# A change to a kernel

A Trainium2 kernel in raw Bass. Each change is traced through the code before it is run; then its result is given, and at the end why.

## The inputs

From the reference program:

~~~python
kernel_name = 'mk_decoder_postln_d1_seqx_r8_9555d8'
~~~

The reference program's inputs, by name, type and shape:

~~~text
x: float32 [4, 256, 256]
ctx_2048: float32 [4, 64, 256]
mask_BxS2_bk0: bool [4, 64]
L0_attn_Wq: float32 [256, 256]
L0_attn_Wk: float32 [256, 256]
L0_attn_Wv: float32 [256, 256]
L0_attn_Wo: float32 [256, 256]
L0_attn_gate: float32 [1, 16, 1, 1]
L0_xattn_norm_w: float32 [256]
L0_xattn_wq: float32 [256, 256]
L0_xattn_wk: float32 [256, 256]
L0_xattn_wv: float32 [256, 256]
L0_xattn_wo: float32 [256, 256]
L0_xattn_wg: float32 [256, 256]
L0_ffn_gate_w: float32 [64, 256]
L0_ffn_wg: float32 [64, 256, 96]
L0_ffn_wu: float32 [64, 256, 96]
L0_ffn_wd: float32 [64, 96, 256]
~~~

## The kernel

This version passes the check below. Parts that the changes do not touch are left out, as marked.

~~~python
from contextlib import ExitStack
import concourse.bass as bass
from concourse import mybir
import numpy as np
ALU = mybir.AluOpType
ACT = mybir.ActivationFunctionType
F32 = mybir.dt.float32
BF16 = mybir.dt.bfloat16
I32 = mybir.dt.int32
U8 = mybir.dt.uint8
AX = mybir.AxisListType
B, T, D = 4, 256, 256
P = 128
NT, NC = T // P, D // P
NH, HD = 16, 16
HC = NH // NC
HV = HD + 1
VW = 32
HG = P // VW
MEM = 64
E, TOPK, INNER, CAP = 64, 8, 96, 64
PAIRS = E // 2
RING = 7
LATE = 12
LATE_GRP = 4
MID = 12
GU_W, WD_W = 2 * 2 * NC * INNER, 2 * D
ROW = D + E + 1
NTOK = B * T
TILES = NTOK // P
ROWS = NTOK + CAP
SLOTS = E * CAP
GRING = 10
YRING = 6
CHAINS = 3
NEG = -1.0e30
PARTS_Q = (0, 1, 2, 0, 1, 0)
PARTS_K = (0, 0, 0, 1, 1, 2)
SPLIT_ROWS = 6 * HD
GRP = 8
W_NAMES = ("q", "k", "v", "o", "xq", "xg", "xo", "xk", "xv")
CONST = {}
# ... lines 43 to 48 left out
CONST_W = _at
PARAM_W = NH + NC
def build(nc, x_tok, x_feat, weights, router, params, ctx_feat, mask_row, mask_col, consts,
          wgu, wd, out):
    with ExitStack() as ctx:
        def sb(name, shape, dt=F32):
            return ctx.enter_context(nc.sbuf_tensor(name, shape, dt))
        def ps(name, shape, dt=F32):
            return ctx.enter_context(nc.psum_tensor(name, shape, dt))
# ... lines 58 to 60 left out
        def carve(shape, dt=F32, of="early"):
            home, pairs = (early, LATE) if of == "early" else (middle, MID)
            n = int(np.prod(shape)) * (1 if dt == F32 else 2) // (1 if dt == F32 else 4)
            v = home[:, taken[of]:taken[of] + n]
            taken[of] += n
            assert taken[of] <= pairs * (GU_W + WD_W)
            names = " ".join("abcdef"[:len(shape)])
            v = v if dt == F32 else v.bitcast(dt)
            return v.rearrange(f"p ({names}) -> p {names}", **dict(zip("abcdef", shape)))
# ... lines 70 to 111 left out
        xq_f = carve([NC, T], of="middle")
# ... lines 113 to 116 left out
        mbias = sb("mbias", [1, B, HC, MEM], BF16)
        ones_row = sb("ones_row", [1, P], BF16)
        xk_f = carve([NC, B, MEM], of="middle")
        xk_blk = carve([NC, HC, MEM], of="middle")
        xv_m = carve([B, NH, HD], of="middle")
        xv_blk = carve([B, NH // 2, 2, HD], of="middle")
        xmax = sb("xmax", [P, NT, NH])
        xp = sb("xp", [P, NT, NH, MEM])
        xp_t = sb("xp_t", [P, NT, NH // 2, P])
        sgate = carve([NT, D], of="middle")
        rsum = sb("rsum", [P, NT, NH])
# ... lines 128 to 131 left out
        row = sb("row", [P, NT, ROW])
# ... lines 133 to 160 left out
        def gath(p):
            r = p % GRING
            return gath_a[:, r] if r < in_probs else gath_b[:, r - in_probs]
        hid_f = mix_a[:].rearrange("p t h d -> p (t h d)")[0:INNER, 0:2 * P].rearrange("p (g s) -> p g s", g=2)
        flat = xp_t[:].rearrange("p t j q -> p (t j q)")
        yw = flat[:, 0:YRING * D].rearrange("p (g d) -> p g d", g=YRING)
        xin = flat[:, YRING * D:(YRING + 2) * D].rearrange("p (g c s) -> p g c s", g=2, c=NC)
# ... lines 168 to 173 left out
        MID_FROM, MID_TO = RING + LATE, RING + LATE + MID
        def place(p):
            if RING <= p < RING + LATE:
                return late_gu[:, p - RING], late_wd[:, p - RING]
            if MID_FROM <= p < MID_TO:
                return mid_gu[:, p - MID_FROM], mid_wd[:, p - MID_FROM]
            r = p if p < RING else (p - LATE - MID) % RING
            return gu_sb[:, r], wd_sb[:, r]
        def late_count(g):
            return 32 * (min((g + 1) * LATE_GRP, LATE) - g * LATE_GRP)
        def loaded(p):
            if RING <= p < RING + LATE:
                g = (p - RING) // LATE_GRP
                return S["late"][g], late_count(g)
            if MID_FROM <= p < MID_TO:
                g = (p - MID_FROM) // LATE_GRP
                return S["late"][g], late_count(g) + 32 * (min((g + 1) * LATE_GRP, MID) - g * LATE_GRP)
            n = p if p < RING else p - LATE - MID
            return S["gu"][n % RING], 32 * (n // RING + 1)
        ACCS = 2 * CHAINS
        fin = early[:, 0:TILES * ACCS * D].rearrange("p (t f d) -> p t f d", t=TILES, f=ACCS)
# ... lines 195 to 198 left out
        fin_base = [32 * len(range(t, PAIRS - LATE - MID, RING)) if t < RING else 0 for t in range(TILES)]
        SA = ps("SA", [P, 1024])
        SB = ps("SB", [P, 1024])
        O = ps("O", [P, 2, 512])
        M = ps("M", [P, 2, 512])
        slot = (SA, SB)
        def work_of(t):
            return (M[:], SA[:].rearrange("p (a c) -> p a c", a=2))[t]
        def scores_of(t):
            return (O[:], SB[:].rearrange("p (a c) -> p a c", a=2))[t]
        def probs_of(g):
            return (probs, probs_more)[g % 4 // 2][:, g % 2]
        def by_feature(cols):
            return cols.rearrange("p (c t) -> p c t", c=NC)
        xin_d = nc.dram_tensor("xin_d", [SLOTS, ROW], F32, kind="Internal").ap()
        acc_d = [nc.dram_tensor(f"acc_d{c}", [2 * ROWS, D], F32, kind="Internal").ap() for c in range(CHAINS)]
        PER = dict(
            xf_in=16, xt_in=16, qk_mm=1, v_mm=1, rot=2, rope=2, v_ev=1, high=1, rest_r=1, mid=1, low=1,
            op_in=16 * 2 * SPLIT_ROWS // HD, fmin=1, fexp=1, feat=1, kfeat_mm=1, kfeat_ev=1,
            mem_mm=1, memory=1, lin_mm=1, s1_mm=GRP, s1_max=GRP, nmax_hi=1, nmax_lo=1, nmax_mm=1, nmax_rows=2, nmax_rows2=2,
            s2_mm=GRP, s2_exp=GRP, av_mm=GRP // 2, att_ev=2, att_mm=1, r_lin=2, r_att=2, mix=2, mixed=1, mixed_mm=1, mixed_ev=1, o_mm=1,
            res1=1, stats=4, mv=4, var=4, rstd=2, x1=2, x1_mm=1, x1_ev=1,
            xq_mm=1, xq_ev=1, gate_mm=1, gate_th=2, kblk=2, x_mm=2, xmax=2, xsub=2, xexp=2,
            xpt_mm=2, xpt_ev=2, xav_mm=2, rsum=NT + 2, rsum_mm=1, rsum_ev=1, xatt=1, xo_mm=1, ygate=1, res2=1,
            x2=2, x2_mm=1, x2_ev=1, lg_mm=1, lmax=1, lbias=1, eprob=2, top=2, tsum=1,
            trec=1, left=2, wraw=1, wrow=2, sel=1, sel_sum=1, pos_mm=1, pval=3, eight=2, idx_slot=1, keycol=2,
            row_out=16, slotted=16 * NT * TOPK,
        )
        S = {n: ctx.enter_context(nc.semaphore(n)) for n in PER}
        for n in ("consts", "wqk_in", "wv_in", "w_in", "par_in", "ctx_in", "gates", "setup", "zeroed", "first_key", "vzero",
                  "zero_out", "maskf", "mbias", "xk_mm", "xk_ev", "xv_mm", "xv_ev", "xv_blk", "k_rows", "fold", "fold_mm",
                  "idx_out", "gt_mm", "xin", "gu_mm", "htanh",
                  "hgate", "hid", "hid_mm", "hid_ev", "wd_mm", "yw", "fadd", "fpair", "fstat", "fmv", "fvar", "fshift",
                  "frstd", "fout", "stored", "passed"):
            S[n] = ctx.enter_context(nc.semaphore(n))
        S["gu"] = [ctx.enter_context(nc.semaphore(f"gu_in{r}")) for r in range(max(RING, TILES))]
        S["gath"] = [ctx.enter_context(nc.semaphore(f"gathered{r}")) for r in range(GRING)]
        S["late"] = [ctx.enter_context(nc.semaphore(f"late_in{r}")) for r in range(-(-LATE // LATE_GRP))]
        S["scat"] = [ctx.enter_context(nc.semaphore(f"scatter{c}")) for c in range(CHAINS)]
        SEEDED = dict(
            sync=("row_out", "op_in"), gpsimd=("low",), scalar=("eprob", "xexp"),
            vector=("x2", "feat", "nmax_lo", "ygate", "mix", "res1", "pval", "sel_sum"),
            tensor=("x_mm", "s2_mm", "av_mm", "lin_mm"))
        BASE = {n: 1 for names in SEEDED.values() for n in names}
        def seed(eng, names):
            for n in names:
                eng.sem_inc(S[n], 1)
        def need(eng, name, b, k=None):
            eng.wait_ge(S[name], b * PER[name] + (PER[name] if k is None else k) + BASE.get(name, 0))
            if eng is nc.sync:
                passed(eng, "passed")
        def prev(eng, name, b):
            eng.wait_ge(S[name], b * PER[name] + BASE[name])
            if eng is nc.sync:
                passed(eng, "passed")
        def passed(eng, which="passed"):
            eng.sem_inc(S[which], 1)
        def pipelined(iteration, last_batch):
            iteration(None, None, 0)
            iteration(0, None, 1)
            for a in range(1, B - 1):
                iteration(a, a - 1, a + 1)
            iteration(B - 1, B - 2, None)
            last_batch(B - 1)
        def load_pair(eng, p):
            gu_p, wd_p = place(p)
            sem, _ = loaded(p)
            eng.dma_start(gu_p, wgu[p]).then_inc(sem, 16)
            eng.dma_start(wd_p, wd[p]).then_inc(sem, 16)
        block = ctx.enter_context(nc.Block())
        @block.sync
        def _(sp):
# ... lines 271 to 280 left out
            def iteration(a, b, c):
# ... lines 282 to 306 left out
                if b is not None:
                    rows_out(b, row)
            def rows_out(b, rows):
                need(sp, "x2", b)
                sp.wait_ge(S["zero_out"], 16 * (1 + CHAINS))
                sp.dma_start(acc_d[0][0:2 * NTOK].rearrange("(b t p h) d -> b h p t d", t=NT, p=P, h=2)[b, 0],
                             rows[:, :, 0:D]).then_inc(S["row_out"], 16)
            def last_batch(b):
                need(sp, "res1", b)
                sp.dma_start(xt[:], x_tok[b + 1]).then_inc(S["xt_in"], 16)
                need(sp, "o_mm", b)
                for p in range(RING, RING + LATE):
                    load_pair(sp, p)
                rows_out(b, row_last)
# ... lines 321 to 329 left out
            def load_rows(p):
                sp.dma_start(gath(p), xin_d[p * P:(p + 1) * P]).then_inc(S["gath"][p % GRING], 16)
# ... lines 332 to 356 left out
        def _(pool):
# ... lines 358 to 362 left out
            nc.gpsimd.memset(vaug[:, :, :, HD:HV], 1.0).then_inc(S["setup"], 1)
            nc.gpsimd.memset(ones_row[:], 1.0).then_inc(S["setup"], 1)
            nc.gpsimd.memset(ones_sq[:], 1.0).then_inc(S["setup"], 1)
            nc.gpsimd.memset(sel_sum[:], 0.0).then_inc(S["setup"], 1)
# ... lines 367 to 389 left out
            def context_keys(b):
                prev(pool, "x_mm", b)
                for n in range(NC):
                    nc.gpsimd.tensor_tensor(
                        xk_blk[:, n], xk_f[:, n, bass.ds(b, 1), :].broadcast_to([P, HC, MEM]),
                        con[:, CONST["xhead_of_row"]].unsqueeze(2).broadcast_to([P, HC, MEM]), ALU.mult
                    ).then_inc(S["kblk"], 1)
            def into_slots(b, idx, rows, tiles, ranks=range(TOPK)):
                for t in tiles:
                    for k in ranks:
                        nc.gpsimd.indirect_dma_start(
                            xin_d, bass.IndirectOffsetOnAxis(ap=idx[:, t, k:k + 1], axis=0), rows[:, t, :], None,
                            bounds_check=SLOTS - 1, oob_is_err=False).then_inc(S["slotted"], 16)
            def rows_ready(b):
                if b == 0:
                    pool.wait_ge(S["zero_out"], 16 * (1 + CHAINS))
                need(pool, "idx_slot", b)
                need(pool, "wrow", b)
                need(pool, "x2", b)
                need(pool, "keycol", b, 1)
# ... lines 410 to 427 left out
            def norm_scale_of(b, t):
                need(pool, "mv", b, NT + t + 1)
                if t == 0:
                    need(pool, "x1", b)
                nc.gpsimd.tensor_scalar(rstd[:, t:t + 1], mv[:, t, 1:2], 1e-5, None, ALU.add).then_inc(S["var"], 1)
                need(pool, "var", b, 4 + t)
                nc.gpsimd.tensor_tensor(rstd[:, t:t + 1], rstd[:, t:t + 1], mhalf[:, 0:1], ALU.pow).then_inc(S["rstd"], 1)
# ... lines 435 to 451 left out
            def scatter(p):
                pool.wait_ge(S["idx_out"], p + 1)
                pool.wait_ge(S["yw"], p + 1)
                if p >= CHAINS:
                    pool.wait_ge(S["scat"][p % CHAINS], 16 * (p // CHAINS))
                nc.gpsimd.indirect_dma_start(acc_d[p % CHAINS], bass.IndirectOffsetOnAxis(ap=idx_out[:, p:p + 1], axis=0),
                                             yw[:, p % YRING, :], None, bounds_check=2 * ROWS - 1, oob_is_err=True,
                                             compute_op=ALU.add).then_inc(S["scat"][p % CHAINS], 16)
# ... lines 460 to 467 left out
        def _(act):
# ... lines 469 to 481 left out
            def setup():
                act.wait_ge(S["xk_mm"], 1)
                nc.scalar.activation(xk_f[:].rearrange("p c b m -> p (c b m)"), M[:, 0, :], ACT.Copy).then_inc(S["xk_ev"], 1)
            def iteration(a, b, c):
                def exp_group(g):
                    need(act, "s2_mm", a, g + 1)
                    if g >= 4:
                        need(act, "av_mm", a, (g - 4) // 2 + 1)
                    nc.scalar.activation(probs_of(g).rearrange("p a k t -> p (a k t)"), slot[g % 2][:], ACT.Exp,
                                         scale=HD ** -0.5).then_inc(S["s2_exp"], 1)
                def features_exp():
                    need(act, "fmin", c)
                    nc.scalar.activation(rot_a[:], rot_a[:], ACT.Exp).then_inc(S["fexp"], 1)
                def high_part():
                    need(act, "rope", c)
                    prev(act, "op_in", c)
                    nc.scalar.activation(parts[:, :, 0], qk[:], ACT.Copy).then_inc(S["high"], 1)
                def middle_part():
                    need(act, "rest_r", c)
                    nc.scalar.activation(parts[:, :, 1], rest[:], ACT.Copy).then_inc(S["mid"], 1)
                def attention_moved(half):
                    need(act, "av_mm", a, 2 * (half + 1))
                    nc.scalar.activation(att_f[:, 2 * half:2 * half + 2].rearrange("p g t -> p (g t)"), O[:, half, :],
                                         ACT.Copy).then_inc(S["att_ev"], 1)
                def context_weights_exp(t):
                    need(act, "xsub", b, t + 1)
                    nc.scalar.activation(xp[:, t], xp[:, t], ACT.Exp, scale=nrm[:, 1, t:t + 1]).then_inc(S["xexp"], 1)
                def context_turned(t):
                    need(act, "xpt_mm", b, t + 1)
                    nc.scalar.activation(xp_t[:, t].rearrange("p j q -> p (j q)"), M[:].rearrange("p a c -> p (a c)"),
                                         ACT.Copy).then_inc(S["xpt_ev"], 1)
                def weight_sums_moved():
                    need(act, "rsum_mm", b)
                    nc.scalar.activation(rsum_f[:].rearrange("p c t -> p (c t)"), M[:, 1, :], ACT.Copy).then_inc(S["rsum_ev"], 1)
                def router_rows():
                    need(act, "x2_mm", b)
                    nc.scalar.activation(x2_f[:].rearrange("p c t -> p (c t)"), M[:, 0, :], ACT.Copy).then_inc(S["x2_ev"], 1)
                def router_exp():
                    need(act, "lbias", b)
                    need(act, "rstd", b)
                    for t in range(NT):
                        nc.scalar.activation(eprob[:, t], M[:, 1, t * E:(t + 1) * E], ACT.Exp,
                                             bias=lbias[:, t:t + 1], scale=nrm[:, 0, t:t + 1]).then_inc(S["eprob"], 1)
                if b is not None:
                    need(act, "x1_mm", b)
                    nc.scalar.activation(x1_f[:].rearrange("p c t -> p (c t)"), M[:, 0, :], ACT.Copy).then_inc(S["x1_ev"], 1)
                    need(act, "xq_mm", b)
                    nc.scalar.activation(xq_f[:].rearrange("p c t -> p (c t)"), M[:, 1, :], ACT.Copy).then_inc(S["xq_ev"], 1)
                    need(act, "gate_mm", b)
                    prev(act, "ygate", b)
# ... lines 532 to 574 left out
                def values():
                    need(act, "v_mm", c)
                    prev(act, "av_mm", c)
                    act.wait_ge(S["setup"], 6)
                    nc.scalar.activation(vaug[:, :, :, 0:HD], O[:, 0, :].rearrange("p (t h d) -> p t h d", t=NT, h=NH),
                                         ACT.Copy).then_inc(S["v_ev"], 1)
# ... lines 581 to 592 left out
            def last_batch(b):
                def moved(ready, dst, src, sem, t):
                    need(act, ready, b, t + 1)
                    nc.scalar.activation(dst[:, :, t * P:(t + 1) * P], by_feature(src), ACT.Copy).then_inc(S[sem], 1)
                def weights_exp(t):
                    need(act, "xsub", b, t + 1)
                    nc.scalar.activation(xp[:, t], xp[:, t], ACT.Exp, scale=nrm[:, 1, t:t + 1]).then_inc(S["xexp"], 1)
                def gate_tanh(t):
                    need(act, "gate_mm", b, t + 1)
                    nc.scalar.activation(sgate[:, t], work_of(t)[:, 0, 0:D], ACT.Tanh, scale=nrm[:, 2, t:t + 1]
                                         ).then_inc(S["gate_th"], 1)
                def weights_moved(t):
                    need(act, "xpt_mm", b, t + 1)
                    nc.scalar.activation(xp_t[:, t].rearrange("p j q -> p (j q)"), scores_of(t).rearrange("p a c -> p (a c)"),
                                         ACT.Copy).then_inc(S["xpt_ev"], 1)
                def router_exp(t):
                    need(act, "lbias", b, t + 1)
                    nc.scalar.activation(eprob[:, t], scores_of(t)[:, 1, 0:E], ACT.Exp,
                                         bias=lbias[:, t:t + 1], scale=nrm[:, 0, t:t + 1]).then_inc(S["eprob"], 1)
# ... lines 612 to 655 left out
        def _(dve):
# ... lines 657 to 659 left out
            def setup():
                dve.wait_ge(S["gates"], 1)
                nc.vector.tensor_scalar(gate_tmp[:], gate_tmp[:], 1.0, None, ALU.add).then_inc(S["gates"], 1)
                dve.wait_ge(S["gates"], 2)
                nc.vector.reciprocal(gate_mem[:], gate_tmp[:]).then_inc(S["gates"], 1)
                dve.wait_ge(S["gates"], 3)
                nc.vector.tensor_scalar(gate_att[:], gate_mem[:], -1.0, 1.0, ALU.mult, ALU.add).then_inc(S["gates"], 1)
                dve.wait_ge(S["ctx_in"], 48)
                nc.vector.tensor_copy(maskf[:], maskc[:]).then_inc(S["maskf"], 1)
                nc.vector.tensor_scalar(mbias[:], maskr[:].unsqueeze(2).broadcast_to([1, B, HC, MEM]), -1.0, -NEG,
                                        ALU.add, ALU.mult).then_inc(S["mbias"], 1)
            def setup_values():
                dve.wait_ge(S["maskf"], 1)
# ... lines 673 to 679 left out
                for e in range(2):
                    nc.vector.tensor_scalar(
                        xv_blk[:, :, :, e, :].rearrange("p b j v -> p (b j) v"),
                        xv_m[:].rearrange("p b (j e) v -> p (b j) e v", e=2)[:, :, e, :],
                        con[:, CONST["half_of_row"]][:, e:e + 1], None, ALU.mult).then_inc(S["xv_blk"], 1)
            def scaled():
                dve.wait_ge(S["w_in"], 16 * 7)
                dve.wait_ge(S["par_in"], 16)
                for w in ("xq", "xg"):
                    for c in range(NC):
                        nc.vector.tensor_scalar(w_sb[w][:, c], w_sb[w][:, c], par[:, NH + c:NH + c + 1], None, ALU.mult
                                                ).then_inc(S["fold"], 1)
            def centred():
                dve.wait_ge(S["fold"], 2 * NC)
                dve.wait_ge(S["fold_mm"], 1)
                for i, w in enumerate(("xq", "xg")):
                    nc.vector.tensor_tensor(w_sb[w][:], w_sb[w][:], M[:, 1, i * D:(i + 1) * D].unsqueeze(1).broadcast_to([P, NC, D]),
                                            ALU.subtract).then_inc(S["fold"], 1)
                nc.vector.tensor_tensor(router_sb[:], router_sb[:], M[:, 0, 0:E].unsqueeze(1).broadcast_to([P, NC, E]),
                                        ALU.subtract).then_inc(S["fold"], 1)
            def statistics(b, ln):
                need(dve, f"res{ln}", b)
                for t in range(NT):
                    nc.vector.bn_stats(stats[:, t], res[:, t]).then_inc(S["stats"], 1)
                need(dve, "stats", b, NT * ln)
                passed(dve, "passed")
                for t in range(NT):
                    nc.vector.bn_aggr(mv[:, t], stats[:, t]).then_inc(S["mv"], 1)
            def normalized(b, ln, dst, x_sem):
                need(dve, "mv", b, NT * ln)
                need(dve, "rstd", b, ln)
                for t in range(NT):
                    nc.vector.tensor_scalar(dst[:, t, 0:D], res[:, t], mv[:, t, 0:1], rstd[:, t:t + 1],
                                            ALU.subtract, ALU.mult).then_inc(S[x_sem], 1)
            def scores_less_max(a, b, t):
                need(dve, "x_mm", b, t + 1)
                sc = M[:].rearrange("p a c -> p (a c)").rearrange("p (h m) -> p h m", m=MEM)
                nc.vector.tensor_reduce(xmax[:, t], sc, AX.X, ALU.max).then_inc(S["xmax"], 1)
                need(dve, "xmax", b, t + 1)
                nc.vector.tensor_tensor(xp[:, t], sc, xmax[:, t].unsqueeze(2).broadcast_to([P, NH, MEM]),
                                        ALU.subtract).then_inc(S["xsub"], 1)
            def iteration(a, b, c):
                def score_max(g):
                    need(dve, "s1_mm", a, g + 1)
                    nc.vector.tensor_reduce(nmax[:, 2 * g:2 * g + 2, :].rearrange("p h t -> p (h t)"),
                                            slot[g % 2][:].rearrange("p (n k) -> p n k", k=T), AX.X, ALU.max,
                                            negate=True).then_inc(S["s1_max"], 1)
                def rotate():
                    need(dve, "qk_mm", c)
# ... lines 729 to 740 left out
                def features():
                    need(dve, "fexp", c)
                    prev(dve, "lin_mm", c)
                    nc.vector.scalar_tensor_tensor(feat[:].rearrange("p a c t -> p (a c t)"),
                                                   qk[:].rearrange("p a c t -> p (a c t)"), 0.0,
                                                   rot_a[:].rearrange("p a c t -> p (a c t)"), ALU.max, ALU.add
                                                   ).then_inc(S["feat"], 1)
                def memory_heads():
                    need(dve, "mem_mm", c)
                    nc.vector.tensor_tensor(
                        memory[:].rearrange("p c (h v) -> p c h v", v=HV),
                        O[:, 0, 0:NC * HC * HV].rearrange("p (c h v) -> p c h v", c=NC, h=HC),
                        con[:, CONST["head_of_row"]].unsqueeze(1).unsqueeze(3).broadcast_to([P, NC, HC, HV]), ALU.mult
                    ).then_inc(S["memory"], 1)
                def memory_out():
                    need(dve, "lin_mm", a)
                    lin = O[:, :, 0:NH * HV].rearrange("p t (h v) -> p t h v", v=HV)
                    nc.vector.reciprocal(r_lin[:], lin[:, :, :, HD]).then_inc(S["r_lin"], 1)
                    need(dve, "r_lin", a, 1)
                    nc.vector.tensor_tensor(r_lin[:], r_lin[:], gate_mem[:].unsqueeze(1).broadcast_to([P, NT, NH]),
                                            ALU.mult).then_inc(S["r_lin"], 1)
                    need(dve, "r_lin", a)
                    nc.vector.tensor_tensor(mix_a[:], lin[:, :, :, 0:HD], r_lin[:].unsqueeze(3).broadcast_to([P, NT, NH, HD]),
                                            ALU.mult).then_inc(S["mix"], 1)
                def weight_sum(t):
                    need(dve, "xexp", b, t + 1)
                    nc.vector.tensor_reduce(rsum[:, t], xp[:, t], AX.X, ALU.add).then_inc(S["rsum"], 1)
                    if t == NT - 1:
                        need(dve, "rsum", b, NT)
                        nc.vector.reciprocal(rsum[:], rsum[:]).then_inc(S["rsum"], 1)
                        need(dve, "rsum", b, NT + 1)
                        nc.vector.tensor_copy(rsum_w[:], rsum[:].unsqueeze(3).broadcast_to([P, NT, NH, HD])).then_inc(S["rsum"], 1)
                def context_out():
                    need(dve, "xav_mm", b)
                    need(dve, "rsum_ev", b)
                    nc.vector.tensor_tensor(xatt_f[:].rearrange("p c t -> p (c t)"), M[:, 0, :],
                                            rsum_f[:].rearrange("p c t -> p (c t)"), ALU.mult).then_inc(S["xatt"], 1)
                def second_norm():
                    need(dve, "xo_mm", b)
                    nc.vector.scalar_tensor_tensor(ygate[:].rearrange("p t d -> p (t d)"), sgate[:].rearrange("p t d -> p (t d)"),
                                                   1.0, M[:, 1, :], ALU.add, ALU.mult).then_inc(S["ygate"], 1)
                    need(dve, "ygate", b)
                    nc.vector.scalar_tensor_tensor(res[:].rearrange("p t d -> p (t d)"), ygate[:].rearrange("p t d -> p (t d)"),
                                                   0.5, x1[:].rearrange("p t d -> p (t d)"), ALU.mult, ALU.add
                                                   ).then_inc(S["res2"], 1)
                    statistics(b, 2)
                def rows():
                    prev(dve, "row_out", b)
                    if b >= 1:
                        need(dve, "slotted", b - 1)
                    dve.wait_ge(S["first_key"], 1)
                    nc.vector.tensor_copy(row[:, :, D + E], keycol[:]).then_inc(S["keycol"], 1)
                    normalized(b, 2, row, "x2")
                def router_max():
                    need(dve, "lg_mm", b)
                    nc.vector.tensor_reduce(lmax[:], M[:, 1, 0:NT * E].rearrange("p (t e) -> p t e", e=E), AX.X, ALU.max,
                                            negate=True).then_inc(S["lmax"], 1)
                    need(dve, "lmax", b)
                    need(dve, "rstd", b)
                    nc.vector.tensor_tensor(lbias[:], lmax[:], rstd, ALU.mult).then_inc(S["lbias"], 1)
                def route():
# ... lines 802 to 805 left out
                    need(dve, "top", b)
                    nc.vector.tensor_reduce(tsum[:], top[:], AX.X, ALU.add).then_inc(S["tsum"], 1)
                    need(dve, "tsum", b)
                    nc.vector.reciprocal(tsum[:], tsum[:]).then_inc(S["trec"], 1)
# ... lines 810 to 895 left out
                if b is not None:
                    router_max()
                    rows()
                    route()
                if a is not None:
# ... lines 901 to 910 left out
                    setup_values()
                    scaled()
            def last_batch(b):
                def less_max(t):
                    need(dve, "x_mm", b, t + 1)
                    sc = scores_of(t).rearrange("p a c -> p (a c)").rearrange("p (h m) -> p h m", m=MEM)
                    nc.vector.tensor_reduce(xmax[:, t], sc, AX.X, ALU.max).then_inc(S["xmax"], 1)
                    need(dve, "xmax", b, t + 1)
                    nc.vector.tensor_tensor(xp[:, t], sc, xmax[:, t].unsqueeze(2).broadcast_to([P, NH, MEM]),
                                            ALU.subtract).then_inc(S["xsub"], 1)
                def weight_sum(t):
                    need(dve, "xexp", b, t + 1)
                    nc.vector.tensor_reduce(rsum[:, t], xp[:, t], AX.X, ALU.add).then_inc(S["rsum"], 1)
                def weight_scale(t):
                    need(dve, "rsum", b, 3 * t + 1)
                    nc.vector.reciprocal(rsum[:, t], rsum[:, t]).then_inc(S["rsum"], 1)
                    need(dve, "rsum", b, 3 * t + 2)
                    nc.vector.tensor_copy(rsum_w[:, t], rsum[:, t].unsqueeze(2).broadcast_to([P, NH, HD])).then_inc(S["rsum"], 1)
                def context_out(t):
                    need(dve, "xav_mm", b, t + 1)
                    need(dve, "rsum_ev", b, t + 1)
                    nc.vector.tensor_tensor(xatt_f[:, :, t * P:(t + 1) * P], by_feature(work_of(t)[:, 1, 0:D]), rsum_f[:, :, t * P:(t + 1) * P],
                                            ALU.mult).then_inc(S["xatt"], 1)
                def residual(t):
                    need(dve, "xo_mm", b, t + 1)
                    nc.vector.scalar_tensor_tensor(ygate[:, t], sgate[:, t], 1.0, work_of(t)[:, 0, 0:D], ALU.add, ALU.mult
                                                   ).then_inc(S["ygate"], 1)
                    need(dve, "ygate", b, t + 1)
                    nc.vector.scalar_tensor_tensor(res[:, t], ygate[:, t], 0.5, x1[:, t], ALU.mult, ALU.add).then_inc(S["res2"], 1)
                def moments(t):
                    need(dve, "res2", b, t + 1)
                    nc.vector.bn_stats(stats[:, t], res[:, t]).then_inc(S["stats"], 1)
                    need(dve, "stats", b, NT + t + 1)
                    nc.vector.bn_aggr(mv[:, t], stats[:, t]).then_inc(S["mv"], 1)
                def router_max(t):
                    need(dve, "lg_mm", b, t + 1)
                    nc.vector.tensor_reduce(lmax[:, t:t + 1], scores_of(t)[:, 1, 0:E], AX.X, ALU.max, negate=True
                                            ).then_inc(S["lmax"], 1)
                    need(dve, "lmax", b, t + 1)
                    need(dve, "rstd", b, 2 + t)
                    nc.vector.tensor_tensor(lbias[:, t:t + 1], lmax[:, t:t + 1], rstd[:, t:t + 1], ALU.mult).then_inc(S["lbias"], 1)
                    need(dve, "mv", b, NT + t + 1)
                    nc.vector.tensor_scalar(row_last[:, t, 0:D], res[:, t], mv[:, t, 0:1], rstd[:, t:t + 1],
                                            ALU.subtract, ALU.mult).then_inc(S["x2"], 1)
                def chosen(t):
# ... lines 956 to 958 left out
                    nc.vector.match_replace(left[:, t], top[:, t], eprob[:, t], -1.0).then_inc(S["left"], 1)
                    nc.vector.tensor_reduce(tsum[:, t:t + 1], top[:, t], AX.X, ALU.add).then_inc(S["tsum"], 1)
                    need(dve, "left", b, t + 1)
                    nc.vector.tensor_scalar(sel[:, t], left[:, t], 0.0, None, ALU.is_lt).then_inc(S["sel"], 1)
# ... lines 963 to 969 left out
                def slots(t):
                    need(dve, "pos_mm", b, t + 1)
                    pos = work_of(t)[:, 1, 0:E]
                    nc.vector.scalar_tensor_tensor(valid[:, t], pos, float(CAP), sel[:, t], ALU.is_lt, ALU.mult).then_inc(S["pval"], 1)
                    nc.vector.scalar_tensor_tensor(place_val[:, t], pos, -1.0, con[:, CONST["base_slot"]], ALU.mult, ALU.add
                                                   ).then_inc(S["pval"], 1)
                    need(dve, "pval", b, 3 * t + 2)
                    nc.vector.tensor_tensor(place_val[:, t], place_val[:, t], valid[:, t], ALU.mult).then_inc(S["pval"], 1)
                    need(dve, "pval", b, 3 * t + 3)
                    nc.vector.max(eight[:, t], place_val[:, t]).then_inc(S["eight"], 1)
                    need(dve, "eight", b, t + 1)
                    nc.vector.tensor_scalar(idx_last[:, t], eight[:, t], -1.0, float(SLOTS), ALU.mult, ALU.add).then_inc(S["idx_slot"], 1)
# ... lines 982 to 1028 left out
            def halves_added(t):
                dve.wait_ge(S["gu"][t], fin_base[t] + 16 * CHAINS)
                nc.vector.tensor_tensor(fin[:, t, 0:3], fin[:, t, 0:3], fin[:, t, 3:6], ALU.add).then_inc(S["fpair"], 1)
            def thirds_added(t, c):
                dve.wait_ge(S["fpair"], t + 1)
                if c == 2:
                    dve.wait_ge(S["fadd"], 2 * t + 1)
                nc.vector.tensor_tensor(fin[:, t, 0], fin[:, t, 0], fin[:, t, c], ALU.add).then_inc(S["fadd"], 1)
            def row_stats(t):
                dve.wait_ge(S["fadd"], 2 * t + 2)
                nc.vector.bn_stats(fstats[:, t], fin[:, t, 0]).then_inc(S["fstat"], 1)
            def row_moments(t):
                dve.wait_ge(S["fstat"], t + 1)
                nc.vector.bn_aggr(fmv[:, t], fstats[:, t]).then_inc(S["fmv"], 1)
            def row_shift(t):
                dve.wait_ge(S["fmv"], t + 1)
                dve.wait_ge(S["frstd"], t + 1)
                nc.vector.tensor_scalar(fshift[:, t:t + 1], fmv[:, t, 0:1], frstd[:, t:t + 1], -1.0, ALU.mult, ALU.mult
                                        ).then_inc(S["fshift"], 1)
# ... lines 1048 to 1060 left out
        def _(pe):
            seed(pe, SEEDED["tensor"])
            def mm(o, l, r, start=True, stop=True):
                return nc.tensor.matmul(o, l, r, start=start, stop=stop)
            def setup():
                pe.wait_ge(S["ctx_in"], 48)
# ... lines 1067 to 1077 left out
            def folded():
                pe.wait_ge(S["setup"], 6)
                pe.wait_ge(S["w_in"], 16 * 7)
                pe.wait_ge(S["xk_ev"], 1)
                for c in range(NC):
                    mm(M[:, 0, 0:E], mean_of[:], router_sb[:, c], c == 0, c == NC - 1)
                pe.wait_ge(S["fold"], 2 * NC)
                for i, w in enumerate(("xq", "xg")):
                    for c in range(NC):
                        m = mm(M[:, 1, i * D:(i + 1) * D], mean_of[:], w_sb[w][:, c], c == 0, c == NC - 1)
                m.then_inc(S["fold_mm"], 1)
            def project(dst, wname, src):
                for o in range(NC):
                    for c in range(NC):
                        i = mm(dst[:, o * T:(o + 1) * T], w_sb[wname][:, c, o * P:(o + 1) * P], src[:, c, :], c == 0, c == NC - 1)
                return i
            def project_tok(dst, wname, src):
                for t in range(NT):
                    for c in range(NC):
                        i = mm(dst[:, t * D:(t + 1) * D], src[:, c, t * P:(t + 1) * P], w_sb[wname][:, c], c == 0, c == NC - 1)
                return i
            def turn(dst, src):
                for t in range(NT):
                    for c in range(NC):
                        i = nc.tensor.transpose(dst[:, c * T + t * P:c * T + (t + 1) * P], src[:, t, c * P:(c + 1) * P], ident)
                return i
            def spare_products(n, bank):
                for _ in range(n):
                    mm(M[:, bank, :], ones_sq[:], ones_sq[:].unsqueeze(1).broadcast_to([P, 4, P]))
            def iteration(a, b, c):
                def first(g):
                    if g == 0:
                        need(pe, "op_in", a)
                        prev(pe, "mix", a)
                    if g == 1:
                        prev(pe, "res1", a)
                        if b is None:
                            pe.wait_ge(S["xv_ev"], B)
                    if g >= 2:
# ... lines 1117 to 1122 left out
                def maxima_turned():
                    need(pe, "nmax_lo", a)
                    if b is None:
                        pe.wait_ge(S["k_rows"], 2)
                    for n in range(2):
                        for t in range(NT):
                            i = nc.tensor.transpose(SB[0:32, n * 512:(n + 1) * 512].bitcast(BF16)[:, t * P:(t + 1) * P],
                                                    nmax_parts[:, t].rearrange("p s h -> p (s h)"), identb[:])
                    i.then_inc(S["nmax_mm"], 1)
# ... lines 1132 to 1147 left out
                def weighted(q):
                    if q == 0:
                        need(pe, "mix", a, 1)
                        if c is not None:
                            need(pe, "rot", c)
                    need(pe, "s2_exp", a, 2 * q + 2)
                    for k in range(NT):
                        for r in range(HG):
                            m = mm(O[r * VW:(r + 1) * VW, q // 2, (q % 2) * T:(q % 2 + 1) * T], vaug[:, k, q * HG + r, :],
                                   probs_of(2 * q + r // 2)[:, r % 2, k, :], k == 0, k == NT - 1)
                    m.then_inc(S["av_mm"], 1)
                def attention_turned(half):
                    need(pe, "att_ev", a, half + 1)
                    if half == 0:
                        need(pe, "s2_exp", a, GRP - 1)
                    for t in range(NT):
                        for n in (2 * half, 2 * half + 1):
                            i = nc.tensor.transpose(SA[:, t * 512 + n * P:t * 512 + (n + 1) * P], att_f[:, n, t * P:(t + 1) * P], ident)
                    return i
                def queries():
                    need(pe, "xf_in", c)
                    if a is not None:
                        need(pe, "mix", a, 1)
                    if b is not None:
                        need(pe, "gate_th", b)
                    project(O[:, 0, :], "q", xf)
                def keys_of_self():
                    project(O[:, 1, :], "k", xf).then_inc(S["qk_mm"], 1)
                def values():
                    if a is None:
                        need(pe, "rot", c)
                        pe.wait_ge(S["wv_in"], 16)
                    project_tok(O[:, 0, :], "v", xf).then_inc(S["v_mm"], 1)
                def key_features():
                    need(pe, "feat", c)
                    if a is not None:
                        need(pe, "att_ev", a)
                    if a is None:
                        pe.wait_ge(S["consts"], 16)
                    for t in range(NT):
                        for n in range(NC):
                            i = nc.tensor.transpose(O[:, 1, t * D + n * P:t * D + (n + 1) * P], feat[:, 1, n, t * P:(t + 1) * P], ident)
                    i.then_inc(S["kfeat_mm"], 1)
                def memory_products():
                    need(pe, "v_ev", c)
                    need(pe, "kfeat_ev", c)
                    for n in range(NC):
                        for t in range(NT):
                            i = mm(O[:, 0, n * HC * HV:(n + 1) * HC * HV], kfeat_tok[:, t, n * P:(n + 1) * P],
                                   vaug[:, t, n * HC:(n + 1) * HC, 0:HV], t == 0, t == NT - 1)
                    i.then_inc(S["mem_mm"], 1)
                def memory_read():
                    need(pe, "memory", c)
                    for t in range(NT):
                        for n in range(NC):
                            i = mm(O[:, t, n * HC * HV:(n + 1) * HC * HV], feat[:, 0, n, t * P:(t + 1) * P], memory[:, n])
                    i.then_inc(S["lin_mm"], 1)
                def context_scores(t):
                    need(pe, "kblk", b)
                    if t == 0:
                        need(pe, "xq_ev", b)
                    else:
                        need(pe, "xsub", b, t)
                    dst = M
                    for n in range(NC):
                        mm(dst[:, n, :], xq_f[:, n, t * P:(t + 1) * P], xk_blk[:, n], True, False)
                        i = mm(dst[:, n, :], ones_row[:], mbias[:, bass.ds(b, 1)].rearrange("o b h m -> o (b h m)"), False, True)
                    i.then_inc(S["x_mm"], 1)
                def context_turned(t):
                    need(pe, "xexp", b, t + 1)
                    dst = M
                    if t == 0:
                        need(pe, "xsub", b)
                    else:
                        need(pe, "xpt_ev", b, t)
                    for j in range(NH // 2):
                        i = nc.tensor.transpose(dst[:, j // 4, (j % 4) * P:(j % 4 + 1) * P],
                                                xp[:, t, 2 * j:2 * j + 2, :].rearrange("p h m -> p (h m)"), ident)
                    i.then_inc(S["xpt_mm"], 1)
                def context_weighted(n):
                    need(pe, "xpt_ev", b)
                    for r in range(HG):
                        j = n * HG + r
                        i = mm(M[r * VW:(r + 1) * VW, 0, n * T:(n + 1) * T], xv_blk[:, bass.ds(b, 1), j].rearrange("p b e v -> p (b e v)"),
                               xp_t[:, :, j, :])
                    i.then_inc(S["xav_mm"], 1)
                def weight_sums_turned():
                    need(pe, "rsum", b)
                    need(pe, "xpt_ev", b)
                    for t in range(NT):
                        for n in range(NC):
                            i = nc.tensor.transpose(M[:, 1, n * T + t * P:n * T + (t + 1) * P],
                                                    rsum_w[:, t, n * HC:(n + 1) * HC].rearrange("p h d -> p (h d)"), ident)
                    i.then_inc(S["rsum_mm"], 1)
                def context_out():
                    need(pe, "xatt", b)
                    need(pe, "rsum_ev", b)
                    project_tok(M[:, 1, :], "xo", xatt_f).then_inc(S["xo_mm"], 1)
                def router_rows():
                    need(pe, "res2", b)
                    turn(M[:, 0, :], res).then_inc(S["x2_mm"], 1)
                def router_scores():
                    need(pe, "x2_ev", b)
                    for t in range(NT):
                        for n in range(NC):
                            i = mm(M[:, 1, t * E:(t + 1) * E], x2_f[:, n, t * P:(t + 1) * P], router_sb[:, n], n == 0, n == NC - 1)
                    i.then_inc(S["lg_mm"], 1)
                def slot_counts():
                    need(pe, "sel", b)
                    prev(pe, "sel_sum", b)
                    pe.wait_ge(S["k_rows"], 3)
                    for t in range(NT):
                        dst = M[:, 1, 256 + t * E:256 + (t + 1) * E]
                        mm(dst, later[:], sel[:, t], True, False)
                        if t == 1:
                            mm(dst, ones_sq[:], sel[:, 0], False, False)
                        mm(dst, ones_sq[:], sel_sum[:, 0], False, False)
                        i = mm(dst, ones_sq[:], sel_sum[:, 1], False, True)
                    i.then_inc(S["pos_mm"], 1)
                if a is not None:
# ... lines 1268 to 1276 left out
                if b is not None:
                    pe.wait_ge(S["setup"], 6)
                    pe.wait_ge(S["xk_ev"], 1)
                    pe.wait_ge(S["mbias"], 1)
                    pe.wait_ge(S["xv_blk"], 2)
                    pe.wait_ge(S["fold"], 2 * NC + 3)
                    need(pe, "res1", b)
# ... lines 1284 to 1368 left out
            def last_batch(b):
                def turned(ready, dst, src, sem, t):
                    need(pe, ready, b, t + 1)
                    for n in range(NC):
                        i = nc.tensor.transpose(dst[:, n * P:(n + 1) * P], src[:, t, n * P:(n + 1) * P], ident)
                    i.then_inc(S[sem], 1)
                def queries(t):
                    need(pe, "x1_ev", b, t + 1)
                    for o in range(NC):
                        for n in range(NC):
                            i = mm(work_of(t)[:, 1, o * P:(o + 1) * P], w_sb["xq"][:, n, o * P:(o + 1) * P], x1_f[:, n, t * P:(t + 1) * P],
                                   n == 0, n == NC - 1)
                    i.then_inc(S["xq_mm"], 1)
                def scores(t):
                    need(pe, "kblk", b)
                    need(pe, "xq_ev", b, t + 1)
                    dst = scores_of(t)
                    for n in range(NC):
                        mm(dst[:, n, :], xq_f[:, n, t * P:(t + 1) * P], xk_blk[:, n], True, False)
                        i = mm(dst[:, n, :], ones_row[:], mbias[:, bass.ds(b, 1)].rearrange("o b h m -> o (b h m)"), False, True)
                    i.then_inc(S["x_mm"], 1)
                def tokens_projected(w, src, sem, t):
                    for n in range(NC):
                        i = mm(work_of(t)[:, 0, 0:D], src[:, n, t * P:(t + 1) * P], w_sb[w][:, n], n == 0, n == NC - 1)
                    i.then_inc(S[sem], 1)
                def weights_turned(t):
                    need(pe, "xsub", b, t + 1)
                    need(pe, "xexp", b, t + 1)
                    dst = scores_of(t)
                    for j in range(NH // 2):
                        i = nc.tensor.transpose(dst[:, j // 4, (j % 4) * P:(j % 4 + 1) * P],
                                                xp[:, t, 2 * j:2 * j + 2, :].rearrange("p h m -> p (h m)"), ident)
                    i.then_inc(S["xpt_mm"], 1)
                def weighted(t):
                    need(pe, "xpt_ev", b, t + 1)
                    for n in range(NC):
                        for r in range(HG):
                            j = n * HG + r
                            i = mm(work_of(t)[r * VW:(r + 1) * VW, 1, n * P:(n + 1) * P],
                                   xv_blk[:, bass.ds(b, 1), j].rearrange("p b e v -> p (b e v)"), xp_t[:, t, j, :])
                    i.then_inc(S["xav_mm"], 1)
                def weight_sums_turned(t):
                    need(pe, "rsum", b, 3 * t + 3)
                    for n in range(NC):
                        i = nc.tensor.transpose(work_of(t)[:, 1, D + n * P:D + (n + 1) * P],
                                                rsum_w[:, t, n * HC:(n + 1) * HC].rearrange("p h d -> p (h d)"), ident)
                    i.then_inc(S["rsum_mm"], 1)
                def context_out(t):
                    need(pe, "gate_th", b, t + 1)
                    need(pe, "xatt", b, t + 1)
                    tokens_projected("xo", xatt_f, "xo_mm", t)
                def router_scores(t):
                    need(pe, "x2_ev", b, t + 1)
                    for n in range(NC):
                        i = mm(scores_of(t)[:, 1, 0:E], x2_f[:, n, t * P:(t + 1) * P], router_sb[:, n], n == 0, n == NC - 1)
                    i.then_inc(S["lg_mm"], 1)
                def slot_counts(t):
                    need(pe, "sel", b, t + 1)
                    dst = work_of(t)[:, 1, 0:E]
                    mm(dst, later[:], sel[:, t], True, False)
                    if t == 1:
                        mm(dst, ones_sq[:], sel[:, 0], False, False)
                    mm(dst, ones_sq[:], sel_sum[:, 0], False, False)
                    mm(dst, ones_sq[:], sel_sum[:, 1], False, True).then_inc(S["pos_mm"], 1)
                need(pe, "res1", b)
                for t in range(NT):
# ... lines 1435 to 1451 left out
                weight_sums_turned(1)
                turned("res2", scores_of(0)[:, 0], res, "x2_mm", 0)
                context_out(1)
                router_scores(0)
# ... lines 1456 to 1497 left out
def place_of(h):
    return (h % HC) * NC + h // HC
_IN = ["x_tok", "x_feat", "weights", "router", "params", "ctx_feat", "mask_row", "mask_col", "consts",
# ... lines 1501 to 1540 left out
def kernel(**inputs):
    import concourse.bacc as bacc
    from concourse.bass_utils import run_bass_kernel_spmd
    nc = bacc.Bacc("TRN2", target_bir_lowering=False, num_devices=1)
    arrays = lay_out(inputs)
    args = [nc.dram_tensor(n, a.shape, mybir.dt.from_np(a.dtype), kind="ExternalInput").ap() for n, a in arrays.items()]
    out = nc.dram_tensor("out", (NTOK // P, P, D), F32, kind="ExternalOutput").ap()
    build(nc, *args, out)
    r = run_bass_kernel_spmd(nc, [arrays], core_ids=[0])
    return r.results[0]["out"].reshape(B, T, D)
~~~

## The check

Each version is built for the chip and then run in the instruction-level simulator with its race detector on. The run must end, and the outputs must be finite and agree with the reference within bounds. A version can fail by a data race, a semaphore race, a deadlock, NaN or inf, wrong values, a read of memory that it has not written, or a refusal by the build. The simulator fills memory that was never written with NaN and refuses most reads of bytes that still belong to an earlier tile. The race detector takes semaphore waits and drains, with what follows from them, as order. Queue order serves between TensorE's matmuls and transposes, except in the row-tile case below; on another engine it does not order a compute instruction's write after an earlier compute instruction's read, whatever the distance. It also counts as data races, when nothing orders them, two engines on one PSUM bank and 32-partition quadrant, reads included; two matmuls from different row tiles of one tiling mode into one bank and quadrant; and two Pool instructions in which different Q7 cores both read or both write the same 16 partitions, the cores being counted from each operand's start partition. A wait on an engine's compute instruction covers its earlier compute instructions. Most reads of SBUF or PSUM bytes last written under another tensor's name are refused, padding included.

## Change 1, to the kernel above

~~~diff
--- before.py
+++ after.py
@@ -208,6 +208,8 @@
             return (O[:], SB[:].rearrange("p (a c) -> p a c", a=2))[t]
         def probs_of(g):
             return (probs, probs_more)[g % 4 // 2][:, g % 2]
+        def by_half(heads):
+            return heads.rearrange("p (n a i) -> p a n i", n=NC, a=2)
         def by_feature(cols):
             return cols.rearrange("p (c t) -> p c t", c=NC)
         xin_d = nc.dram_tensor("xin_d", [SLOTS, ROW], F32, kind="Internal").ap()
@@ -764,7 +766,8 @@
                                             ALU.mult).then_inc(S["mix"], 1)
                 def weight_sum(t):
                     need(dve, "xexp", b, t + 1)
-                    nc.vector.tensor_reduce(rsum[:, t], xp[:, t], AX.X, ALU.add).then_inc(S["rsum"], 1)
+                    nc.vector.tensor_reduce(by_half(rsum[:, t]), xp[:, t].rearrange("p (a n i) m -> p a n i m", a=2, n=NC),
+                                            AX.X, ALU.add).then_inc(S["rsum"], 1)
                     if t == NT - 1:
                         need(dve, "rsum", b, NT)
                         nc.vector.reciprocal(rsum[:], rsum[:]).then_inc(S["rsum"], 1)
@@ -920,7 +923,8 @@
                                             ALU.subtract).then_inc(S["xsub"], 1)
                 def weight_sum(t):
                     need(dve, "xexp", b, t + 1)
-                    nc.vector.tensor_reduce(rsum[:, t], xp[:, t], AX.X, ALU.add).then_inc(S["rsum"], 1)
+                    nc.vector.tensor_reduce(by_half(rsum[:, t]), xp[:, t].rearrange("p (a n i) m -> p a n i m", a=2, n=NC),
+                                            AX.X, ALU.add).then_inc(S["rsum"], 1)
                 def weight_scale(t):
                     need(dve, "rsum", b, 3 * t + 1)
                     nc.vector.reciprocal(rsum[:, t], rsum[:, t]).then_inc(S["rsum"], 1)
@@ -1101,6 +1105,18 @@
                     for c in range(NC):
                         i = nc.tensor.transpose(dst[:, c * T + t * P:c * T + (t + 1) * P], src[:, t, c * P:(c + 1) * P], ident)
                 return i
+            def pair_of(n, r):
+                return (r // 2) * 4 + n * 2 + r % 2
+            def masked_scores(dst, b, t):
+                for half in range(2):
+                    mm(dst[:, half, :], ones_row[:], mbias[:, bass.ds(b, 1)].rearrange("o b h m -> o (b h m)"), True, False)
+                for n in range(NC):
+                    for half in range(2):
+                        rows = slice(half * P // 2, (half + 1) * P // 2)
+                        heads = slice(half * HC // 2, (half + 1) * HC // 2)
+                        i = mm(dst[:, half, n * 256:(n + 1) * 256], xq_f[rows, n, t * P:(t + 1) * P],
+                               xk_blk[rows, n, heads].rearrange("p h m -> p (h m)"), False, n == NC - 1)
+                return i
             def spare_products(n, bank):
                 for _ in range(n):
                     mm(M[:, bank, :], ones_sq[:], ones_sq[:].unsqueeze(1).broadcast_to([P, 4, P]))
@@ -1208,11 +1224,7 @@
                         need(pe, "xq_ev", b)
                     else:
                         need(pe, "xsub", b, t)
-                    dst = M
-                    for n in range(NC):
-                        mm(dst[:, n, :], xq_f[:, n, t * P:(t + 1) * P], xk_blk[:, n], True, False)
-                        i = mm(dst[:, n, :], ones_row[:], mbias[:, bass.ds(b, 1)].rearrange("o b h m -> o (b h m)"), False, True)
-                    i.then_inc(S["x_mm"], 1)
+                    masked_scores(M, b, t).then_inc(S["x_mm"], 1)
                 def context_turned(t):
                     need(pe, "xexp", b, t + 1)
                     dst = M
@@ -1229,7 +1241,7 @@
                     for r in range(HG):
                         j = n * HG + r
                         i = mm(M[r * VW:(r + 1) * VW, 0, n * T:(n + 1) * T], xv_blk[:, bass.ds(b, 1), j].rearrange("p b e v -> p (b e v)"),
-                               xp_t[:, :, j, :])
+                               xp_t[:, :, pair_of(n, r), :])
                     i.then_inc(S["xav_mm"], 1)
                 def weight_sums_turned():
                     need(pe, "rsum", b)
@@ -1382,11 +1394,7 @@
                 def scores(t):
                     need(pe, "kblk", b)
                     need(pe, "xq_ev", b, t + 1)
-                    dst = scores_of(t)
-                    for n in range(NC):
-                        mm(dst[:, n, :], xq_f[:, n, t * P:(t + 1) * P], xk_blk[:, n], True, False)
-                        i = mm(dst[:, n, :], ones_row[:], mbias[:, bass.ds(b, 1)].rearrange("o b h m -> o (b h m)"), False, True)
-                    i.then_inc(S["x_mm"], 1)
+                    masked_scores(scores_of(t), b, t).then_inc(S["x_mm"], 1)
                 def tokens_projected(w, src, sem, t):
                     for n in range(NC):
                         i = mm(work_of(t)[:, 0, 0:D], src[:, n, t * P:(t + 1) * P], w_sb[w][:, n], n == 0, n == NC - 1)
@@ -1405,7 +1413,7 @@
                         for r in range(HG):
                             j = n * HG + r
                             i = mm(work_of(t)[r * VW:(r + 1) * VW, 1, n * P:(n + 1) * P],
-                                   xv_blk[:, bass.ds(b, 1), j].rearrange("p b e v -> p (b e v)"), xp_t[:, t, j, :])
+                                   xv_blk[:, bass.ds(b, 1), j].rearrange("p b e v -> p (b e v)"), xp_t[:, t, pair_of(n, r), :])
                     i.then_inc(S["xav_mm"], 1)
                 def weight_sums_turned(t):
                     need(pe, "rsum", b, 3 * t + 3)
~~~

### Trace

1. The hunks, in diff order:
   - `by_half`: new view helper, `p (n a i) -> p a n i`, with n=2, a=2, i=4.
   - `weight_sum(t)` in `iteration`: the reduce writes `by_half(rsum[:, t])` and reads `xp[:, t]` as `p a n i m`. Semaphore `rsum` is kept.
   - `weight_sum(t)` in `last_batch`: the same edit.
   - `pair_of(n, r)`: new index map into the pair axis of `xp_t`.
   - `masked_scores(dst, b, t)`: two mask products, then four products on 64 rows each, over `xq_f`, `xk_blk`, `mbias` and `ones_row`, into two PSUM banks.
   - `context_scores`: six products into `M` instead of four; `x_mm` on the last.
   - `context_weighted`: `xp_t[:, :, pair_of(n, r), :]` replaces index `j`.
   - `scores` in `last_batch`: `masked_scores(scores_of(t), b, t)`, in `O` or `SB`.
   - `weighted` in `last_batch`: the same `xp_t` index change.

2. `by_half` on `rsum[:, t]`, shape [128, 16]. Position (a, n, i) addresses element n*8 + a*4 + i, giving shape [128, 2, 2, 4] with free steps 4, 8, 1. First (0,0,0) is 0; middle (1,0,2) is 6; last (1,1,3) is 15. Each of the 16 elements is named once, all inside the row, with partitions from dim 0 alone.

3. The reduce source `xp[:, t].rearrange("p (a n i) m -> p a n i m", a=2, n=NC)` has shape [128, 2, 2, 4, 64]. Reducing the last axis gives [128, 2, 2, 4], the output's shape. Is a source with four free dims legal? The Trainium skill (SBUF page) describes the operand encoding as a 4-D tensor layout of step and count pairs, with partitions carried separately. The source is also contiguous over (a, n, i). Four pairs fit, and the output needs three. Both operands are fp32 in SBUF on VectorE, so the build has no ground for refusal in the printed lines.

4. Score placement in `masked_scores`. For `half`=0, rows are 0:64 and heads 0:4; for `half`=1, rows are 64:128 and heads 4:8. The destination is `dst[:, half, n*256:(n+1)*256]`, with 4*64 = 256 columns. Head i of the slice lands at flat slot half*8 + n*4 + i. The actual head is n*8 + half*4 + i. Slot 0 holds head 0; slot 4 (half 0, n 1) holds head 8; slot 8 holds head 4; slot 15 holds head 15.

5. Does dropping half the rows lose terms? `xk_blk[:, n]` is `xk_f` times `con[:, CONST["xhead_of_row"]]`. With 16 features per head, heads 0:4 lie on rows 0:64 if row p belongs to head p//16. The constant's values are left out. Printed evidence on the output side: `context_weighted` puts pair j = n*4 + r, value (e, v), on partition 32r + 16e + v, which is p//16 = 2r + e inside chunk n. `weight_sums_turned` reads `rsum_w`, the sums broadcast over `HD`, in the same order. That supports natural order for context heads without proving the constant or the `xq` weight layout. No printed line contradicts it.

6. Accumulation state. The first product for each `half` is the mask with `start=True` over all 512 columns and 128 output partitions. By the Trainium skill (PSUM page) it clears the bank's bits and sets those of the columns it writes. The `half`=1 mask starts in the second bank, so it leaves the first alone. The products for n=0 cover columns 0:256 and those for n=1 cover 256:512, all with `start=False`, so each adds once onto the mask. No later `start=True` falls inside the group.

7. `stop` is False at n=0 and True at n=1, so no product that writes columns 0:256 has `stop` set. Does a reader get a partial value? Every product for those columns precedes the last one, which carries `x_mm`, and `last_mm` has no observable effect on hardware. The value is complete when `less_max` passes `need(dve, "x_mm", b, t + 1)`.

8. Mask arithmetic. `mbias` is (mask - 1) * 1e30: zero when kept, about -1e30 when masked. Mask first gives 0 + score or -1e30 + score, the same as score first up to rounding. The mask repeats over `HC`, so its 8*64 columns suit any head order.

9. Row tiles and banks. Rows 0:64 write only bank 0 of `dst`; rows 64:128 write only bank 1. For n=0 then n=1 the sequence is banks 0, 1, 0, 1, so the two 64-row tiles never share a bank. The destinations are `M`, `O` and `SB` viewed as two 512-column fp32 banks, so `half` is truly the bank index.

10. Does the mask collide with `half`=1? `ones_row` has one partition, starting at 0, so it uses the first row tile in the 32-row size. The `half`=1 data starts at row 64 with the 64-row size. Both write bank 1. The check's conflict is between different row tiles of one tiling mode; these are two modes. The exception to queue order across row tiles needs notice too, since this is a write followed by an accumulation from another row position. As the check words it, a change of mode leaves queue order in force. This is the least comfortable access in the diff.

11. Operand legality. `xq_f[rows, n, t*128:(t+1)*128]` is [64, 128] and `xk_blk[rows, n, heads]` flattens to [64, 256]. Both start at partition 0 or both at 64, legal tile rows. The moving width is at most 512, and each product's two operands share a dtype: fp32 for the data, bf16 for the mask.

12. Completion. The last product is `half`=1, n=1. Does its increment cover `half`=0, n=1 in another row tile? The Trainium skill (TensorE page) says matmuls start and complete in program order, so one increment on the last is sound. `x_mm` still rises once per t. `prev(pool, "x_mm", b)` therefore still protects `xk_blk`, and `need(pe, "xq_ev", ...)` and `need(pe, "kblk", b)` still precede the reads. No wait was removed with the old blocks.

13. The softmax side. `xmax[:, t]` and the subtraction stay in slot order on both sides. `rsum` becomes head order: slot (a, n, i) feeds element n*8 + a*4 + i, exactly step 4's map. `reciprocal` and `rsum_w` then serve the unchanged turned layout.

14. The pair axis. The transposes put slots 2j and 2j+1 at `xp_t` index j. For n=0, r=0, `pair_of` is 0: heads 0, 1. For n=0, r=2 it is 4: slots 8, 9, heads 4, 5, while `xv_blk` index 2 holds heads 4, 5. For n=1, r=1 it is 3: slots 6, 7, heads 10, 11, against index 5. For n=1, r=3 it is 7: slots 14, 15, heads 14, 15, against index 7. The map agrees, and both consumers received it. `need(pe, "xpt_ev", b)` covers all eight pairs, and the per-t form does so in `last_batch`.

15. Weighing: the permutation closes end to end, the counts are unchanged, and each 64-row tile owns its bank. The riskiest new access is the `half`=1 data accumulating on the one-row mask in the same bank, closed by `ones_row[:]` being a one-partition operand and hence another tiling mode. Remaining doubt lies in that mode distinction and in the unseen `xhead_of_row` values. The forecast is a pass.

Verdict before the run: it passes the check (chance of passing: 79 in 100).

### Result

The version passed the check. It also gave the right result on a Trainium2 chip.

## Why change 1 passed

A near version failed with a data race:

~~~text
PsumBankConflict: PSUM bank conflict (core 0): PE WRITE(M) and the earlier PE WRITE(M) both use PSUM bank 6, partitions 0-31, and nothing orders them: the earlier instruction is PE instruction #231 and engine PE is only synchronized with PE instructions through #220. PSUM collision: two Tensor Engine matmuls from different row tiles (stationary operands at SBUF partitions 0 and 64, tiling mode 64x128) write the same PSUM bank quadrant (partitions 0-127 and 0-127) without ordering. The PE array runs different row tiles of one tiling mode concurrently; on trn2 this is NRT error 1004 (PSUM_COLLISION) at 4 or more fp32 columns per matmul and silently wrong sums at 1-2 columns.
[cut]
~~~

From that version to this one (the hunks that bear on the fault; 5 others are left out):

~~~diff
--- before.py
+++ after.py
@@ -1102,12 +1106,15 @@
                         i = nc.tensor.transpose(dst[:, c * T + t * P:c * T + (t + 1) * P], src[:, t, c * P:(c + 1) * P], ident)
                 return i
+            def pair_of(n, r):
+                return (r // 2) * 4 + n * 2 + r % 2
             def masked_scores(dst, b, t):
+                for half in range(2):
+                    mm(dst[:, half, :], ones_row[:], mbias[:, bass.ds(b, 1)].rearrange("o b h m -> o (b h m)"), True, False)
                 for n in range(NC):
-                    mm(dst[:, n, :], ones_row[:], mbias[:, bass.ds(b, 1)].rearrange("o b h m -> o (b h m)"), True, False)
-                for n, half in ((0, 0), (1, 1), (0, 1), (1, 0)):
-                    rows = slice(half * P // 2, (half + 1) * P // 2)
-                    heads = slice(half * HC // 2, (half + 1) * HC // 2)
-                    i = mm(dst[:, n, half * 256:(half + 1) * 256], xq_f[rows, n, t * P:(t + 1) * P],
-                           xk_blk[rows, n, heads].rearrange("p h m -> p (h m)"), False, True)
+                    for half in range(2):
+                        rows = slice(half * P // 2, (half + 1) * P // 2)
+                        heads = slice(half * HC // 2, (half + 1) * HC // 2)
+                        i = mm(dst[:, half, n * 256:(n + 1) * 256], xq_f[rows, n, t * P:(t + 1) * P],
+                               xk_blk[rows, n, heads].rearrange("p h m -> p (h m)"), False, n == NC - 1)
                 return i
             def spare_products(n, bank):
~~~

The risk lies in where the four 64-row products of `masked_scores` land. This version writes `dst[:, half, n * 256:(n + 1) * 256]` with rows chosen by `half`, so row tile 0 (rows 0:64) writes only the first bank and row tile 64 only the second. Both trips of n add within one row tile per bank, where queue order serves.

The near version wrote `dst[:, n, half * 256:(half + 1) * 256]` in the order `((0, 0), (1, 1), (0, 1), (1, 0))`. There (0, 0) and (0, 1) put rows 0:64 and rows 64:128 into one bank, in disjoint columns. The message names stationary partitions 0 and 64, mode 64x128 and bank 6. Counting `SA`, `SB`, `O`, `M` at two banks each, bank 6 is the first of `M`, so the pair is likely those two products. Interleaving them did not order them.

The deciding rule is in the message, the check's text and the PSUM skill page: different row tiles of one tiling mode must not write one bank and quadrant unordered. The one-row mask also starts at row 0 and precedes the row-64 products in the second bank. It passed, which fits its being in another tiling mode. The changed head order is undone by `pair_of` and `by_half`.

The trace in hindsight. The forecast was right. Step 9 decided it: rows 0:64 go only to the first bank, rows 64:128 only to the second, in the sequence 0, 1, 0, 1.

Step 5 rested on the left-out values of `xhead_of_row`; the right result on the simulator and the chip settles that doubt for this kernel. Step 10 inferred that a change of tiling mode keeps queue order; the pass settles it for the detector in this sequence, and the chip gave the right result, without proving a general rule. The pass also settles step 3's four free dims as legal for this reduce.

To carry over. When a matmul is split into products on partial row ranges, list row tile, tiling mode and PSUM bank for each one, and check that different row tiles of one mode do not write one bank and quadrant unordered; disjoint columns do not help. If that reorders the outputs, follow the new order through every consumer.
